# A change to a kernel

A Trainium2 kernel in raw Bass. Each change is traced through the code before it is run; then its result is given, and at the end why.

## The inputs

From the reference program:

~~~python
kernel_name = 'mk_flamingo_gated_d1_seqx_r4_15c073'
~~~

The reference program's inputs, by name, type and shape:

~~~text
x: float32 [4, 1024, 256]
ctx_1024: float32 [4, 77, 256]
fside_1xSxS2_0: float32 [1, 1024, 77]
g_xattn: float32 [1]
g_ffn: float32 [1]
L0_xattn_W1: float32 [256, 256]
L0_xattn_b1: float32 [256]
L0_xattn_W2: float32 [256, 256]
L0_xattn_b2: float32 [256]
L0_ffn_router_w: float32 [256, 8]
L0_ffn_router_b: float32 [8]
L0_ffn_w1: float32 [8, 256, 2048]
L0_ffn_w2: float32 [8, 1024, 256]
~~~

## The kernel

This version passes the check below. Parts that the changes do not touch are left out, as marked.

~~~python
from contextlib import ExitStack
import concourse.bass as bass
from concourse import mybir
FP32 = mybir.dt.float32
FP32R = mybir.dt.float32r
I32 = mybir.dt.int32
ALU = mybir.AluOpType
ACT = mybir.ActivationFunctionType
AX = mybir.AxisListType
P = 128
def flamingo_block(nc, x, ctx_kv, mask, g_xattn, g_ffn, w1, b1, w2, b2, router_w, router_b, e_w1, e_w2, out):
    B, S, D = x.shape
    KEYS = ctx_kv.shape[1]
    E, _, F2 = e_w1.shape
    F = F2 // 2
    DC = D // P
    NG = S // P
    N = B * S
    NT = N // P
    KB = B * KEYS
    EPS = 1e-5
    SCALE = float(D) ** -0.5
    ROW = D + 3
    MIN_TILES = 3
    PIECES = 3
    PW = F2
    EW = PIECES * PW
    MAXT = NT + MIN_TILES * (E - 1)
    COLS = (MAXT + 2 + 1) // 2 * 2
    HALF = 512
    HC = HALF // P
    HOT = 4
    DVE_HOT, ACT_HOT = 3, 3
    RANGES = ((0, NG // 2), (NG // 2, NG - 1), (NG - 1, NG))
    RES = 4
    XR = 4
    assert DC == 2 and F == 2 * HALF and (F // P) * D == PW and D * F2 == DC * P * PW
    x_groups = x.rearrange("b (s p) d -> s p b d", p=P)
    mask_groups = mask.rearrange("a (s p) k -> p (a s) k", p=P)
    out_rows = out.rearrange("b s d -> (b s) d")
    rows = nc.dram_tensor("residual_rows", (N, ROW), FP32).ap()
    rows_groups = rows.rearrange("(b s p) c -> s p b c", b=B, p=P)
    GATE = ROW - 1
    e_w1_pieces = e_w1.rearrange("e (k p) n -> (e k) p n", p=P)
    e_w2_pieces = e_w2.rearrange("e (c p) n -> e p c n", p=P)
    with ExitStack() as top:
        def buffers(stack, make):
            return lambda name, shape, dt=FP32: stack.enter_context(make(name, shape, dt))
        sb = buffers(top, nc.sbuf_tensor)
        def sem(name):
            return top.enter_context(nc.semaphore(name))
        w_hi = sb("w_hi", [P, 2 * EW], FP32R)
        w_lo = sb("w_lo", [P, 2 * EW], FP32R)
        staging = sb("staging", [P, PIECES * PW])
        ident = sb("ident", [P, P])
        col_of_tile = sb("col_of_tile", [P, COLS])
        tanh_g = sb("tanh_g", [P, 2])
        idx_gather = sb("idx_gather", [P, COLS], I32)
        idx_scatter = sb("idx_scatter", [P, COLS], I32)
        tables = sb("tables", [4, P], I32)
        tile_expert, tile_first, tile_piece, last_sorted = (tables[r:r + 1, :] for r in range(4))
        part1 = ExitStack()
        sb1 = buffers(part1, nc.sbuf_tensor)
        ps1 = buffers(part1, nc.psum_tensor)
        x_in = sb1("x_in", [P, XR, B, D])
        x_row = sb1("x_row", [P, 2, B, GATE])
        mask_in = sb1("mask_in", [P, NG, KEYS])
# ... lines 68 to 71 left out
        router_c = sb1("router_c", [P, DC, E])
# ... lines 73 to 104 left out
        bq_wide = sb0("bq_wide", [P, DC, P])
        router_in = sb0("router_in", [P, DC, E])
        mean_of = sb0("mean_of", [P, P])
        gates_in = sb0("gates_in", [P, 2])
        kp_t = sb0("kp_t", [P, DC, KB])
        prep.close()
        sbr = buffers(part1, nc.sbuf_tensor)
        before = sbr("before", [P, P])
# ... lines 113 to 115 left out
        expert_m8 = sbr("expert_m8", [P, E])
        token_mN = sbr("token_mN", [P, NT])
        onehot = sbr("onehot", [P, E, NT])
        work_a = sbr("work_a", [P, NT, E])
        work_b = sbr("work_b", [P, NT, E])
        best = sbr("best", [P, NT])
        first = sbr("first", [P, NT])
        gate = sbr("gate", [P, NT])
        cum = sbr("cum", [P, E * NT])
        starts = sbr("starts", [P, E + 1])
        counts_i = sbr("counts_i", [P, E], I32)
        tiles_i = sbr("tiles_i", [P, E], I32)
        tiles_f = sbr("tiles_f", [P, E])
        bounds = sbr("bounds", [P, E + 1])
        shift = sbr("shift", [P, E])
        pos_i = sbr("pos_i", [P, 3, NT], I32)
        pos_f = sbr("pos_f", [P, 2, NT])
        slot_hot_r = sbr("slot_hot", [P, NT, P], FP32R)
        slot_hot = slot_hot_r[:].bitcast(FP32)
        tile_hot = sbr("tile_hot", [P, NT, COLS], FP32R)
        part_iota = sbr("part_iota", [P, 1])
        tab_w = sbr("tab_w", [P, 2, E])
        tab_k = sbr("tab_k", [P, 3])
        tab = sbr("tab", [P, 4])
        ps_q = [ps1(f"ps_q{k}", [P, B * P]) for k in range(DC)]
        ps_x = [ps1(f"ps_x{k}", [P, B * P]) for k in range(DC)]
        ps_s = ps1("ps_s", [P, 512])
        ps_p = ps1("ps_p", [P, 512])
        ps_o = ps1("ps_o", [P, 2, D])
        ps_l = ps1("ps_l", [P, 512])
        part1.close()
        part2 = ExitStack()
        sb2 = buffers(part2, nc.sbuf_tensor)
        ps2 = buffers(part2, nc.psum_tensor)
        idx_now = sb2("idx_now", [P, 2], I32)
# ... lines 151 to 163 left out
        py = ps2("py", [P, HALF])
# ... lines 165 to 167 left out
        misc_loaded = sem("misc_loaded")
# ... lines 169 to 171 left out
        consts_ready = sem("consts_ready")
        tanh_ready = sem("tanh_ready")
        prep_pe = sem("prep_pe")
# ... lines 175 to 199 left out
        x1t_psum = sem("x1t_psum")
        x1t_ready = sem("x1t_ready")
        logits_psum = sem("logits_psum")
        logits_ready = sem("logits_ready")
        route_step = sem("route_step")
        route_pool = sem("route_pool")
        centered = sem("centered")
        gate_exp = sem("gate_exp")
        onehot_ready = sem("onehot_ready")
        ranks_psum = sem("ranks_psum")
        pos_ready = sem("pos_ready")
        gate_step = sem("gate_step")
        gate_ready = sem("gate_ready")
        gates_stored = sem("gates_stored")
        act_distance = sem("act_distance")
        act_slot_hot = sem("act_slot_hot")
        pool_slot_hot = sem("pool_slot_hot")
        tile_hot_ready = sem("tile_hot_ready")
        lists_step = sem("lists_step")
        lists_ready = sem("lists_ready")
        tables_ready = sem("tables_ready")
        w_hi_ready = sem("w_hi_ready")
        w_ready = sem("w_ready")
        idx_now_ready = sem("idx_now_ready")
        gathered = sem("gathered")
        res_ready = sem("res_ready")
        xnorm_ready = sem("xnorm_ready")
        xt_psum = sem("xt_psum")
        xhi_ready = sem("xhi_ready")
        xlo_ready = sem("xlo_ready")
        up_psum = [sem(f"up_psum{j}") for j in range(2)]
# ... lines 231 to 238 left out
        NB = NT // HOT
        W_CHUNK = PW // 2
        N_CHUNK = PIECES * PW // W_CHUNK
        block = top.enter_context(nc.Block())
        @block.sync
        def _(sp):
            def store_gates(k):
                sp.wait_ge(gate_ready, k + 1)
                with nc.allow_non_contiguous_dma(reason="one column of the rows"):
                    for g in range(*RANGES[k]):
                        sp.dma_start(rows_groups[g][:, :, GATE:ROW], gate[:, g * B:(g + 1) * B].unsqueeze(2)
                                     ).then_inc(gates_stored, 16)
            sp.dma_start(ctx_in[:], ctx_kv.rearrange("b k d -> k b d")).then_inc(proj_loaded, 16)
            sp.dma_start(w1_in[:], w1.rearrange("(c p) d -> p c d", p=P)).then_inc(proj_loaded, 16)
            sp.dma_start(w2_in[:], w2.rearrange("(c p) d -> p c d", p=P)).then_inc(proj_loaded, 16)
            with nc.allow_non_contiguous_dma(reason="small vectors"):
                sp.dma_start(b1_in[:], b1.rearrange("(c p) -> p c", p=P)).then_inc(proj_loaded, 16)
                sp.dma_start(b2_in[:], b2.rearrange("(c p) -> p c", p=P)).then_inc(proj_loaded, 16)
            sp.dma_start(x_in[:, 0], x_groups[0]).then_inc(x_loaded[0], 16)
            sp.dma_start(gates_in[:, 0:1], g_xattn.partition_broadcast(P)).then_inc(misc_loaded, 16)
            sp.dma_start(gates_in[:, 1:2], g_ffn.partition_broadcast(P)).then_inc(misc_loaded, 16)
            sp.dma_start(mask_in[:], mask_groups).then_inc(misc_loaded, 16)
            sp.dma_start(router_in[:], router_w.rearrange("(c p) e -> p c e", p=P)).then_inc(misc_loaded, 16)
            sp.dma_start(router_b_all[:], router_b.partition_broadcast(P)).then_inc(misc_loaded, 16)
            for g in range(1, XR):
                sp.dma_start(x_in[:, g], x_groups[g]).then_inc(x_loaded[g], 16)
            for k in range(DC):
                if k:
                    sp.wait_ge(piece_loaded, 16 * k)
                sp.dma_start(staging[:, k * PW:(k + 1) * PW], e_w1_pieces[k]).then_inc(piece_loaded, 16)
            sp.wait_ge(piece_loaded, 16 * DC)
            sp.dma_start(staging[:, DC * PW:EW].rearrange("p (c n) -> p c n", n=D), e_w2_pieces[0]).then_inc(piece_loaded, 16)
            for g in range(NG):
                if g + XR < NG:
                    sp.wait_ge(x1_ready, 2 * (g + 1))
                    sp.dma_start(x_in[:, g % XR], x_groups[g + XR]).then_inc(x_loaded[g % XR], 16)
                sp.wait_ge(rstd2_ready, g + 1)
                sp.dma_start(rows_groups[g][:, :, 0:GATE], x_row[:, g % 2]).then_inc(rows_stored[g % 2], 16)
                if g == NG - 2:
                    store_gates(0)
            store_gates(1)
            store_gates(2)
            for p in range(PIECES, E * PIECES):
                e, k = divmod(p, PIECES)
                sp.wait_ge(w_ready, p + 1 - PIECES)
                sp.wait_ge(piece_loaded, 16 * p)
                at = staging[:, k * PW:(k + 1) * PW]
                if k < DC:
                    sp.dma_start(at, e_w1_pieces[e * DC + k]).then_inc(piece_loaded, 16)
                else:
                    sp.dma_start(at.rearrange("p (c n) -> p c n", n=D), e_w2_pieces[e]).then_inc(piece_loaded, 16)
        @block.gpsimd
        def _(pool):
            step = [0]
            def link(instruction):
                step[0] += 1
                instruction.then_inc(pool_step, 1)
                pool.wait_ge(pool_step, step[0])
            link(nc.gpsimd.memset(ident[:], 0.0))
            nc.gpsimd.affine_select(out=ident[:], in_=ident[:], compare_op=ALU.not_equal, fill=1.0, base=0,
                                    pattern=[[-1, P]], channel_multiplier=1).then_inc(consts_ready, 1)
            nc.gpsimd.memset(mean_of[:], 1.0 / D)
            nc.gpsimd.memset(minus_half[:], -0.5).then_inc(consts_ready, 1)
            def norm1(g):
                r = g % 2
                pool.wait_ge(mv1_ready, g + 1)
                if g >= 2:
                    pool.wait_ge(masked_ready, g - 1)
                link(nc.gpsimd.tensor_scalar(var_eps[:, 0, r], mv1[:, r, :, 1], EPS, None, ALU.add))
                nc.gpsimd.tensor_tensor(out=rstd1[:, r], in0=var_eps[:, 0, r], in1=minus_half[:],
                                        op=ALU.pow).then_inc(rstd1_ready, 1)
            def mask1(g):
                if g == 0:
                    pool.wait_ge(misc_loaded, 80)
                    pool.wait_ge(bias_ready, 1)
                if g >= 2:
                    pool.wait_ge(masked_ready, g - 1)
                nc.gpsimd.tensor_tensor(out=mask_c[:, g % 2], in0=bias_c[:].rearrange("p (b k) -> p b k", b=B),
                                        in1=mask_in[:, g:g + 1, :].to_broadcast([P, B, KEYS]),
                                        op=ALU.add).then_inc(mask_c_ready, 1)
            def norm2(g):
                r = g % 2
                pool.wait_ge(mv2_ready, g + 1)
                link(nc.gpsimd.tensor_scalar(var_eps[:, 1, r], mv2[:, r, :, 1], EPS, None, ALU.add))
                link(nc.gpsimd.tensor_tensor(out=rstd2[:, g], in0=var_eps[:, 1, r], in1=minus_half[:], op=ALU.pow))
                nc.gpsimd.tensor_copy(x_row[:, r, :, D + 1], rstd2[:, g])
                nc.gpsimd.tensor_tensor(out=x_row[:, r, :, D], in0=mv2[:, r, :, 0], in1=rstd2[:, g],
                                        op=ALU.mult).then_inc(rstd2_ready, 1)
            def low0(c):
                pool.wait_ge(w_hi_ready, c + 1)
                at = slice(c * W_CHUNK, (c + 1) * W_CHUNK)
                lo = nc.gpsimd.tensor_tensor(out=w_lo[:, at], in0=staging[:, at], in1=w_hi[:, at].bitcast(FP32),
                                             op=ALU.subtract)
                if c % 2:
                    lo.then_inc(w_ready, 1)
            rstep = [0]
            def rlink(instruction):
                rstep[0] += 1
                instruction.then_inc(route_pool, 1)
                pool.wait_ge(route_pool, rstep[0])
            def routing_constants():
# ... lines 340 to 343 left out
                nc.gpsimd.memset(ones_wide[:], 1.0)
                nc.gpsimd.iota(part_iota[:], [[0, 1]], base=0, channel_multiplier=1, allow_small_or_imprecise_dtypes=True)
                nc.gpsimd.iota(slot_iota[:], [[1, P]], base=0, channel_multiplier=0, allow_small_or_imprecise_dtypes=True)
                nc.gpsimd.iota(expert_m8[:], [[1, E]], base=-E, channel_multiplier=0, allow_small_or_imprecise_dtypes=True)
                nc.gpsimd.iota(token_mN[:].rearrange("p (g b) -> p g b", b=B), [[P, NG], [S, B]], base=-N,
                               channel_multiplier=1, allow_small_or_imprecise_dtypes=True)
                nc.gpsimd.iota(col_of_tile[:], [[1, COLS]], base=0, channel_multiplier=0,
                               allow_small_or_imprecise_dtypes=True).then_inc(consts_ready, 1)
            norm1(0)
            mask1(0)
            for i in range(1, NG + 2):
                if i < NG:
                    norm1(i)
                    mask1(i)
                if 0 <= i - 2 < NG:
                    norm2(i - 2)
                if 0 <= i - 2 < N_CHUNK:
                    low0(i - 2)
                if i == NG // 2:
                    routing_constants()
            pool.wait_ge(pos_ready, 1)
            pool.wait_ge(consts_ready, 3)
            for n in range(DVE_HOT + ACT_HOT, NB):
                for t in range(n * HOT, (n + 1) * HOT):
                    last = nc.gpsimd.tensor_scalar(slot_hot_r[:, t], slot_iota[:], pos_f[:, 1, t:t + 1], None, ALU.is_equal)
                last.then_inc(pool_slot_hot, 1)
            pool.wait_ge(lists_ready, 2)
            pool.wait_ge(tables_ready, 1)
            for i in range(2):
                pool.wait_ge(rows_stored[i], 16 * (NG // 2))
            pool.wait_ge(gates_stored, 16 * NG)
            last_tile = pool.value_load(last_sorted[:, 0:1], min_val=E * MIN_TILES - 1, max_val=MAXT - 1)
            total = pool.snap(last_tile + 1)
            def last_row(t):
                return N - 1 if isinstance(t, int) else pool.snap((t >> 6) + (N - 1))
            def gather(t, now):
                nc.gpsimd.tensor_copy(idx_now[:, 0:1], idx_gather[:, bass.ds(t, 1)]).then_inc(idx_now_ready, 1)
                pool.wait_ge(idx_now_ready, now + 1)
                pool.indirect_dma_start(x_sorted[:], None, rows, bass.IndirectOffsetOnAxis(ap=idx_now[:, 0:1], axis=0),
                                        bounds_check=last_row(t), oob_is_err=False).then_inc(gathered, 16)
            def scatter(t, now):
                pool.wait_ge(out_ready, t + 2)
                nc.gpsimd.tensor_copy(idx_now[:, 1:2], idx_scatter[:, bass.ds(t, 1)]).then_inc(idx_now_ready, 1)
                pool.wait_ge(idx_now_ready, now + 1)
                pool.indirect_dma_start(out_rows, bass.IndirectOffsetOnAxis(ap=idx_now[:, 1:2], axis=0), out_tile[:],
                                        None, bounds_check=last_row(t), oob_is_err=False).then_inc(scattered, 16)
            def low_part(t):
                piece = pool.value_load(tile_piece[:, bass.ds(t, 1)], min_val=0, max_val=E * PIECES - 1)
                with pool.If(piece > 0):
                    src = pool.snap((piece % PIECES) * PW)
                    dst = pool.snap(((piece // PIECES) & 1) * EW + src)
                    pool.wait_ge(w_hi_ready, piece + (N_CHUNK - PIECES + 1))
                    nc.gpsimd.tensor_tensor(out=w_lo[:, bass.ds(dst, PW)], in0=staging[:, bass.ds(src, PW)],
                                            in1=w_hi[:, bass.ds(dst, PW)].bitcast(FP32), op=ALU.subtract).then_inc(w_ready, 1)
            for t in range(3):
                if t:
                    pool.wait_ge(xnorm_ready, t)
                    pool.wait_ge(res_ready, t)
                gather(t, t)
            low_part(0)
            with pool.Fori(1, total) as t:
                pool.wait_ge(xnorm_ready, t + 2)
                pool.wait_ge(res_ready, t + 2)
                gather(t + 2, t * 2 + 1)
                scatter(t - 1, t * 2 + 2)
                low_part(t)
            scatter(last_tile, total * 2 + 1)
            pool.wait_ge(gathered, total * 16 + 32)
            pool.wait_ge(scattered, total * 16)
        @block.scalar
        def _(act):
            act.wait_ge(misc_loaded, 80)
            nc.scalar.activation(tanh_g[:], gates_in[:], ACT.Tanh).then_inc(tanh_ready, 1)
            act.wait_ge(prep_pe, 1)
            nc.scalar.copy(w2_t[:], ps_q[0][:].rearrange("p (c d) -> p c d", c=DC)).then_inc(prep_sb, 1)
            act.wait_ge(prep_pe, 2)
            nc.scalar.copy(ctx_t[:, 0], ps_x[0][:, 0:KB]).then_inc(prep_sb, 1)
            act.wait_ge(prep_pe, 4)
            nc.scalar.copy(m_t[:], ps_p[:].rearrange("p (c d) -> p c d", c=DC)).then_inc(mt_ready, 1)
            act.wait_ge(prep_pe, 6)
            act.wait_ge(prep_dve, 4)
            nc.scalar.activation(kp_t[:, 0], ps_q[0][:, 0:KB], ACT.Identity, bias=bq[:, 0:1]).then_inc(prep_sb, 1)
            act.wait_ge(prep_pe, 8)
            nc.scalar.mul(keys_t[:, 0], ps_x[0][:, 0:KB], SCALE).then_inc(prep_sb, 1)
            def high0(c):
                if c % 2 == 0:
                    act.wait_ge(piece_loaded, 16 * (c // 2 + 1))
                at = slice(c * W_CHUNK, (c + 1) * W_CHUNK)
                nc.scalar.copy(w_hi[:, at], staging[:, at]).then_inc(w_hi_ready, 1)
            def copy_xt(g):
                act.wait_ge(xt1_psum, g + 1)
                if g:
                    act.wait_ge(scores_psum, g)
                for k in range(DC):
                    last = nc.scalar.copy(x_t[:, k], ps_q[k][:])
                last.then_inc(xt1_ready, 1)
            def copy_pt(g):
                act.wait_ge(pt_psum, g + 1)
                if g:
                    act.wait_ge(attn_psum, 2 * g)
                nc.scalar.copy(probs_t[:], ps_p[0:KEYS, :]).then_inc(pt_ready, 1)
            def copy_x1t(g):
                act.wait_ge(x1t_psum, g + 1)
                if g:
                    act.wait_ge(logits_psum, g)
                for k in range(DC):
                    last = nc.scalar.copy(x1_t[:, k], ps_x[k][:])
                last.then_inc(x1t_ready, 1)
            def softmax(g):
                r = g % 2
                act.wait_ge(max_ready, g + 1)
                if g >= 2:
                    act.wait_ge(pt_psum, g - 1)
                    act.wait_ge(inv_ready, g - 1)
                for b in range(B):
                    last = nc.scalar.activation(probs[:, r, b], masked[:, b], ACT.Exp, bias=neg_max[:, r, b:b + 1],
                                                accum_out=prob_sum[:, r, b:b + 1])
                last.then_inc(probs_ready, 1)
            def exp_logits(k):
                act.wait_ge(centered, k + 1)
                ts = slice(RANGES[k][0] * B, RANGES[k][1] * B)
                nc.scalar.activation(work_b[:, ts], work_b[:, ts], ACT.Exp).then_inc(gate_exp, 1)
# ... lines 466 to 481 left out
            act.wait_ge(pos_ready, 1)
            act.wait_ge(consts_ready, 3)
            for n in range(DVE_HOT, DVE_HOT + ACT_HOT):
                for t in range(n * HOT, (n + 1) * HOT):
# ... lines 486 to 488 left out
                batch = slice(n * HOT, (n + 1) * HOT)
                nc.scalar.activation(slot_hot_r[:, batch], slot_hot[:, batch], ACT.Relu, bias=ones[:, 0:1], scale=-1.0).then_inc(act_slot_hot, 1)
            act.wait_ge(tab_psum, 1)
            nc.scalar.copy(tables[:], ps_l[0:4, 0:P]).then_inc(tables_ready, 1)
# ... lines 493 to 495 left out
            def x_high(t):
                act.wait_ge(xt_psum, t + 1)
                nc.scalar.copy(xt_hi[:], px[:, 0:D].rearrange("p (k n) -> p k n", k=DC)).then_inc(xhi_ready, 1)
            def residual_copy(t):
                act.wait_ge(gathered, t * 16 + 16)
                act.wait_ge(gathered, t * 16 + 16)
                nc.scalar.copy(residual[:, bass.ds((t & (RES - 1)) * ROW, ROW)], x_sorted[:]).then_inc(res_ready, 1)
            def gate_half(t, j, start):
                act.wait_ge(up_psum[j], t + 1)
                if not start:
                    act.wait_ge(hidden_ready[j], t)
                nc.scalar.activation(silu[:, j], pa[j][:], ACT.Silu).then_inc(silu_ready[j], 1)
            def h_high(t, j, start):
                act.wait_ge(ht_psum[j], t + 1)
                if not start:
                    act.wait_ge(down_psum[j], t + j)
                nc.scalar.copy(ht_hi[:, j], ph[j][:]).then_inc(hhi_ready[j], 1)
            residual_copy(0)
            x_high(0)
            def tile(t, start):
# ... lines 516 to 519 left out
                gate_half(t, 1, start)
                piece = act.value_load(tile_piece[:, bass.ds(t, 1)], min_val=0, max_val=E * PIECES - 1)
                first = act.value_load(tile_first[:, bass.ds(t, 1)], min_val=0, max_val=MAXT)
                h_high(t, 0, start)
                with act.If(piece > 0):
# ... lines 525 to 530 left out
                h_high(t, 1, start)
            tile(0, True)
            with act.Fori(1, total) as t:
                tile(t, False)
        @block.vector
        def _(dve):
            dve.wait_ge(proj_loaded, 80)
            nc.vector.tensor_reduce(w1_mean[:, 0], w1_in[:], AX.X, ALU.add).then_inc(prep_dve, 1)
            dve.wait_ge(prep_dve, 1)
            nc.vector.tensor_scalar(w1_mean[:, 1], w1_mean[:, 0], 1.0 / D, None, ALU.mult).then_inc(prep_dve, 1)
            dve.wait_ge(prep_dve, 2)
            nc.vector.tensor_tensor(out=w1_c[:], in0=w1_in[:], in1=w1_mean[:, 1].unsqueeze(2).to_broadcast([P, DC, D]),
                                    op=ALU.subtract).then_inc(prep_dve, 1)
            dve.wait_ge(prep_pe, 2)
            nc.vector.tensor_copy(ctx_t[:, 1], ps_x[1][:, 0:KB]).then_inc(prep_sb, 1)
            dve.wait_ge(tanh_ready, 1)
            nc.vector.tensor_scalar(values[:], ctx_in[:], tanh_g[0:KEYS, 0:1], None, ALU.mult)
            dve.wait_ge(prep_pe, 3)
            nc.vector.tensor_tensor(out=router_c[:], in0=router_in[:],
                                    in1=ps_o[:, 1, 0:E].unsqueeze(1).to_broadcast([P, DC, E]), op=ALU.subtract)
            dve.wait_ge(prep_pe, 4)
            nc.vector.tensor_tensor(out=bq[:], in0=ps_l[:, 0:DC], in1=b2_in[:], op=ALU.add).then_inc(prep_dve, 1)
            dve.wait_ge(prep_dve, 4)
            nc.vector.tensor_copy(bq_wide[:], bq[:].unsqueeze(2).to_broadcast([P, DC, P])).then_inc(prep_dve, 1)
            dve.wait_ge(prep_pe, 5)
            nc.vector.tensor_copy(m_c[:], ps_s[:].rearrange("p (c d) -> p c d", c=DC)).then_inc(prep_sb, 1)
            dve.wait_ge(prep_pe, 6)
            nc.vector.tensor_scalar(kp_t[:, 1], ps_q[1][:, 0:KB], bq[:, 1:2], None, ALU.add).then_inc(prep_sb, 1)
            def last_of_preparation():
                dve.wait_ge(prep_pe, 7)
                nc.vector.tensor_scalar(bias_c[:], ps_o[:].rearrange("p a d -> p (a d)")[:, 0:KB], SCALE, None,
                                        ALU.mult).then_inc(bias_ready, 1)
                dve.wait_ge(prep_pe, 8)
                nc.vector.tensor_scalar(keys_t[:, 1], ps_x[1][:, 0:KB], SCALE, None, ALU.mult).then_inc(prep_sb, 1)
            def stats1(g):
                r = g % 2
                dve.wait_ge(x_loaded[g % XR], 16 * (g // XR + 1))
                for b in range(B):
                    last = nc.vector.bn_stats(bn1[:, r, b], x_in[:, g % XR, b])
                last.then_inc(bn1_ready, 1)
                dve.wait_ge(bn1_ready, g + 1)
                if g >= 2:
                    dve.wait_ge(rstd1_ready, g - 1)
                for b in range(B):
                    last = nc.vector.bn_aggr(mv1[:, r, b], bn1[:, r, b])
                last.then_inc(mv1_ready, 1)
            def mask_and_max(g):
# ... lines 578 to 583 left out
                for b in range(B):
                    last = nc.vector.scalar_tensor_tensor(out=masked[:, b], in0=ps_s[:, b * KEYS:(b + 1) * KEYS],
                                                          scalar=rstd1[:, r, b:b + 1], in1=mask_c[:, r, b],
                                                          op0=ALU.mult, op1=ALU.add)
                last.then_inc(masked_ready, 1)
                dve.wait_ge(masked_ready, g + 1)
                nc.vector.tensor_reduce(neg_max[:, r], masked[:], AX.X, ALU.max, negate=True).then_inc(max_ready, 1)
            def invert_sums(g):
                r = g % 2
                dve.wait_ge(probs_ready, g + 1)
                nc.vector.reciprocal(prob_inv[:, r], prob_sum[:, r]).then_inc(inv_ready, 1)
                dve.wait_ge(inv_ready, g + 1)
            def add_attention(g, half):
                r = g % 2
                dve.wait_ge(attn_psum, 2 * g + half + 1)
                if half == 0 and g >= 2:
                    dve.wait_ge(rows_stored[r], 16 * (g // 2))
                    dve.wait_ge(x1t_psum, g - 1)
                for b in range(2 * half, 2 * half + 2):
                    last = nc.vector.scalar_tensor_tensor(out=x_row[:, r, b, 0:D], in0=ps_o[:, b % 2],
                                                          scalar=prob_inv[:, r, b:b + 1], in1=x_in[:, g % XR, b],
                                                          op0=ALU.mult, op1=ALU.add)
                last.then_inc(x1_ready, 1)
# ... lines 607 to 618 left out
            def keep_logits(g):
                dve.wait_ge(logits_psum, g + 1)
                nc.vector.tensor_copy(logits[:, g * B:(g + 1) * B], ps_l[:, 0:B * E].rearrange("p (b e) -> p b e", b=B)
                                      ).then_inc(logits_ready, 1)
            gstep = [0]
            def glink(instruction):
                gstep[0] += 1
                instruction.then_inc(gate_step, 1)
                dve.wait_ge(gate_step, gstep[0])
            def choose(k):
# ... lines 629 to 631 left out
                def over_experts(v):
                    return v.unsqueeze(2).to_broadcast([P, n, E])
                def over_tiles(v):
                    return v.unsqueeze(1).to_broadcast([P, n, E])
# ... lines 636 to 641 left out
                nc.vector.tensor_tensor(out=work_b[:, ts], in0=logits[:, ts], in1=over_experts(best[:, ts]),
                                        op=ALU.subtract).then_inc(centered, 1)
                glink(nc.vector.tensor_tensor(out=work_a[:, ts], in0=logits[:, ts], in1=over_experts(best[:, ts]), op=ALU.is_equal))
                dve.wait_ge(consts_ready, 3)
                glink(nc.vector.tensor_tensor(out=work_a[:, ts], in0=work_a[:, ts], in1=over_tiles(expert_m8[:]), op=ALU.mult))
                glink(nc.vector.tensor_reduce(first[:, ts], work_a[:, ts], AX.X, ALU.min))
                nc.vector.tensor_tensor(out=onehot[:, :, ts].rearrange("p e t -> p t e"), in0=over_tiles(expert_m8[:]),
                                        in1=over_experts(first[:, ts]), op=ALU.is_equal).then_inc(onehot_ready, 1)
            def gates(k):
                ts = slice(RANGES[k][0] * B, RANGES[k][1] * B)
                dve.wait_ge(gate_exp, k + 1)
                dve.wait_ge(onehot_ready, k + 1)
                glink(nc.vector.tensor_reduce(best[:, ts], work_b[:, ts], AX.X, ALU.add))
                glink(nc.vector.reciprocal(first[:, ts], best[:, ts]))
                nc.vector.tensor_scalar(gate[:, ts], first[:, ts], tanh_g[:, 1:2], None, ALU.mult).then_inc(gate_ready, 1)
            stats1(0)
            last_of_preparation()
# ... lines 659 to 681 left out
            step = [0]
            def link(instruction):
                step[0] += 1
                instruction.then_inc(route_step, 1)
                dve.wait_ge(route_step, step[0])
# ... lines 687 to 695 left out
            link(nc.vector.tensor_tensor_scan(bounds[:, 1:E + 1], ones_wide[:, 0:E], tiles_f[:], 0.0, ALU.mult, ALU.add))
            link(nc.vector.scalar_tensor_tensor(out=shift[:], in0=bounds[:, 0:E], scalar=float(P), in1=starts[:, 0:E],
                                                op0=ALU.mult, op1=ALU.subtract))
            wa = work_a[:].rearrange("p t e -> p (t e)")
            wa_et = wa.rearrange("p (e t) -> p e t", t=NT)
            nc.vector.tensor_scalar(tab_w[:, 0], bounds[:, 0:E], part_iota[:], None, ALU.is_le)
            link(nc.vector.tensor_tensor(out=wa, in0=cum[:], in1=ps_q[1][:, 0:E * NT], op=ALU.subtract))
            nc.vector.tensor_tensor(out=tab_w[:, 1], in0=tab_w[:, 0], in1=bounds[:, 0:E], op=ALU.mult)
            link(nc.vector.tensor_tensor(out=cum[:], in0=wa, in1=ps_q[0][:, 0:E * NT], op=ALU.add))
            nc.vector.tensor_reduce(tab_k[:, 0:1], tab_w[:, 0], AX.X, ALU.add)
            nc.vector.tensor_reduce(tab[:, 1:2], tab_w[:, 1], AX.X, ALU.max)
            link(nc.vector.tensor_tensor(out=wa_et, in0=cum[:].rearrange("p (e t) -> p e t", t=NT),
                                         in1=shift[:].unsqueeze(2).to_broadcast([P, E, NT]), op=ALU.add))
            nc.vector.tensor_tensor(out=tab_k[:, 1:2], in0=part_iota[:], in1=tab[:, 1:2], op=ALU.subtract)
            link(nc.vector.tensor_tensor(out=wa_et, in0=wa_et, in1=onehot[:], op=ALU.mult))
            nc.vector.scalar_tensor_tensor(out=tab_k[:, 2:3], in0=tab_k[:, 0:1], scalar=float(PIECES),
                                           in1=tab_k[:, 1:2], op0=ALU.mult, op1=ALU.add)
            link(nc.vector.tensor_reduce(first[:], wa_et.rearrange("p e t -> p t e"), AX.X, ALU.add))
            nc.vector.scalar_tensor_tensor(out=tab_k[:, 2:3], in0=tab_k[:, 1:2], scalar=float(PIECES),
                                           in1=tab_k[:, 2:3], op0=ALU.is_lt, op1=ALU.mult)
            nc.vector.tensor_scalar(tab[:, 0:1], tab_k[:, 0:1], -1.0, None, ALU.add)
            link(nc.vector.tensor_copy(pos_i[:, 0], first[:]))
            nc.vector.tensor_scalar(pos_i[:, 1], pos_i[:, 0], 7, None, ALU.arith_shift_right)
            link(nc.vector.tensor_scalar(pos_i[:, 2], pos_i[:, 0], P - 1, None, ALU.bitwise_and))
            nc.vector.tensor_copy(pos_f[:], pos_i[:, 1:3]).then_inc(pos_ready, 1)
            nc.vector.tensor_scalar(tab[:, 3:4], bounds[:, E:E + 1], -1.0, None, ALU.add)
            nc.vector.scalar_tensor_tensor(out=tab[:, 2:3], in0=tab_k[:, 2:3], scalar=float(E * PIECES),
                                           in1=tab_k[:, 2:3], op0=ALU.is_lt, op1=ALU.mult).then_inc(tab_ready, 1)
            dve.wait_ge(pos_ready, 1)
            for n in range(NB):
                batch = slice(n * HOT, (n + 1) * HOT)
                if n < DVE_HOT:
                    nc.vector.tensor_tensor(out=slot_hot_r[:, batch], in0=slot_iota[:].unsqueeze(1).to_broadcast([P, HOT, P]),
                                            in1=pos_f[:, 1, batch].unsqueeze(2).to_broadcast([P, HOT, P]), op=ALU.is_equal)
                for t in range(n * HOT, (n + 1) * HOT):
                    last = nc.vector.tensor_scalar(tile_hot[:, t], col_of_tile[:], pos_f[:, 0, t:t + 1], token_mN[:, t:t + 1],
                                                   ALU.is_equal, ALU.mult)
                last.then_inc(tile_hot_ready, 1)
            dve.wait_ge(lists_step, 1)
            nc.vector.tensor_scalar(idx_gather[:], ps_s[:, 0:COLS], float(N), float(N - 1), ALU.add, ALU.min).then_inc(lists_ready, 1)
            nc.vector.tensor_scalar(idx_scatter[:], ps_s[:, 0:COLS], float(N), None, ALU.add).then_inc(lists_ready, 1)
            dve.wait_ge(lists_ready, 2)
            dve.wait_ge(tables_ready, 1)
            last_tile = dve.value_load(last_sorted[:, 0:1], min_val=E * MIN_TILES - 1, max_val=MAXT - 1)
            total = dve.snap(last_tile + 1)
            def norm(t):
                dve.wait_ge(gathered, t * 16 + 16)
                if not (isinstance(t, int) and t == 0):
                    dve.wait_ge(xt_psum, t)
                nc.vector.tensor_scalar(x_norm[:], x_sorted[:, 0:D], x_sorted[:, D + 1:D + 2], x_sorted[:, D:D + 1],
                                        ALU.mult, ALU.subtract).then_inc(xnorm_ready, 1)
            def x_low(t):
                dve.wait_ge(xhi_ready, t + 1)
                nc.vector.tensor_tensor(out=xt_lo[:], in0=px[:, 0:D].rearrange("p (k n) -> p k n", k=DC),
                                        in1=xt_hi[:].bitcast(FP32), op=ALU.subtract).then_inc(xlo_ready, 1)
            def multiply(t, j, start):
                dve.wait_ge(silu_ready[j], t + 1)
                if not start:
                    dve.wait_ge(ht_psum[j], t)
                nc.vector.tensor_tensor(out=hidden[:, j], in0=pg[j][:], in1=silu[:, j], op=ALU.mult
                                        ).then_inc(hidden_ready[j], 1)
            def h_low(t, j):
                dve.wait_ge(hhi_ready[j], t + 1)
                nc.vector.tensor_tensor(out=ht_lo[:, j], in0=ph[j][:], in1=ht_hi[:, j].bitcast(FP32),
                                        op=ALU.subtract).then_inc(hlo_ready[j], 1)
            def finish(t):
                if not (isinstance(t, int) and t == 0):
                    dve.wait_ge(scattered, t * 16)
                dve.wait_ge(down_psum[1], t + 2)
                nc.vector.scalar_tensor_tensor(out=out_tile[:], in0=py[:, 0:D], scalar=residual[:, bass.ds((t & (RES - 1)) * ROW + GATE, 1)],
                                               in1=residual[:, bass.ds((t & (RES - 1)) * ROW, D)], op0=ALU.mult,
                                               op1=ALU.add).then_inc(out_ready, 1)
            def tile(t, start):
                multiply(t, 0, start)
                norm(t + 1)
                x_low(t + 1)
                multiply(t, 1, start)
                h_low(t, 0)
                if not start:
                    finish(t - 1)
                h_low(t, 1)
            dve.sem_inc(out_ready, 1)
            norm(0)
            x_low(0)
            tile(0, True)
            tile(1, False)
            with dve.Fori(2, total) as t:
                tile(t, False)
            finish(last_tile)
        @block.tensor
        def _(pe):
            mm = nc.tensor.matmul
            pe.wait_ge(proj_loaded, 80)
            pe.wait_ge(consts_ready, 1)
            for k in range(DC):
                for oc in range(DC):
                    last = nc.tensor.transpose(ps_q[0][:, k * D + oc * P:k * D + (oc + 1) * P],
                                               w2_in[:, oc, k * P:(k + 1) * P], ident[:])
            last.then_inc(prep_pe, 1)
            for dc in range(DC):
                for b in range(B):
                    last = nc.tensor.transpose(ps_x[dc][:, b * KEYS:(b + 1) * KEYS], ctx_in[:, b, dc * P:(dc + 1) * P],
                                               ident[0:KEYS, 0:KEYS])
            last.then_inc(prep_pe, 1)
            pe.wait_ge(misc_loaded, 80)
            pe.wait_ge(consts_ready, 2)
            for k in range(DC):
                last = mm(ps_o[:, 1, 0:E], mean_of[:], router_in[:, k], start=k == 0, stop=k == DC - 1)
            last.then_inc(prep_pe, 1)
            pe.wait_ge(prep_sb, 3)
            for oc in range(DC):
                for k in range(DC):
                    mm(ps_l[:, oc:oc + 1], w2_t[:, k, oc * P:(oc + 1) * P], b1_in[:, k:k + 1], start=k == 0,
                       stop=k == DC - 1)
            for dc in range(DC):
                for k in range(DC):
                    last = mm(ps_p[:, dc * D:(dc + 1) * D], w1_in[:, k, dc * P:(dc + 1) * P], w2_t[:, k], start=k == 0,
                              stop=k == DC - 1)
            last.then_inc(prep_pe, 1)
            pe.wait_ge(prep_dve, 3)
            for oc in range(DC):
                for k in range(DC):
                    last = mm(ps_s[:, oc * D:(oc + 1) * D], w2_t[:, k, oc * P:(oc + 1) * P], w1_c[:, k], start=k == 0,
                              stop=k == DC - 1)
            last.then_inc(prep_pe, 1)
            pe.wait_ge(mt_ready, 1)
            for oc in range(DC):
                for k in range(DC):
                    last = mm(ps_q[oc][:, 0:KB], m_t[:, k, oc * P:(oc + 1) * P], ctx_t[:, k], start=k == 0, stop=k == DC - 1)
            last.then_inc(prep_pe, 1)
            pe.wait_ge(prep_sb, 6)
            pe.wait_ge(prep_dve, 5)
            for k in range(DC):
                last = mm(ps_o[:].rearrange("p a d -> p (a d)")[:, 0:KB], bq_wide[:, k], kp_t[:, k], start=k == 0,
                          stop=k == DC - 1)
            last.then_inc(prep_pe, 1)
            for dc in range(DC):
                for k in range(DC):
                    last = mm(ps_x[dc][:, 0:KB], m_c[:, k, dc * P:(dc + 1) * P], kp_t[:, k], start=k == 0, stop=k == DC - 1)
            last.then_inc(prep_pe, 1)
            def transpose_tokens(g):
                pe.wait_ge(x_loaded[g % XR], 16 * (g // XR + 1))
                if g:
                    pe.wait_ge(xt1_ready, g)
                for k in range(DC):
                    for b in range(B):
                        last = nc.tensor.transpose(ps_q[k][:, b * P:(b + 1) * P], x_in[:, g % XR, b, k * P:(k + 1) * P],
                                                   ident[:])
                last.then_inc(xt1_psum, 1)
            def transpose_probs(g):
                pe.wait_ge(probs_ready, g + 1)
                if g:
                    pe.wait_ge(pt_ready, g)
                for b in range(B):
                    last = nc.tensor.transpose(ps_p[0:KEYS, b * P:(b + 1) * P], probs[:, g % 2, b], ident[:])
                last.then_inc(pt_psum, 1)
            def transpose_x1(g):
                pe.wait_ge(x1_ready, 2 * (g + 1))
                if g:
                    pe.wait_ge(x1t_ready, g)
                for k in range(DC):
                    for b in range(B):
                        last = nc.tensor.transpose(ps_x[k][:, b * P:(b + 1) * P], x_row[:, g % 2, b, k * P:(k + 1) * P],
                                                   ident[:])
                last.then_inc(x1t_psum, 1)
            def scores(g):
                pe.wait_ge(xt1_ready, g + 1)
                if g:
                    pe.wait_ge(masked_ready, g)
                for b in range(B):
                    for k in range(DC):
                        last = mm(ps_s[:, b * KEYS:(b + 1) * KEYS], x_t[:, k, b * P:(b + 1) * P],
                                  keys_t[:, k, b * KEYS:(b + 1) * KEYS], start=k == 0, stop=k == DC - 1)
                last.then_inc(scores_psum, 1)
            def attend(g, half):
                if half == 0:
                    pe.wait_ge(pt_ready, g + 1)
                if g or half:
                    pe.wait_ge(x1_ready, 2 * g + half)
                for b in range(2 * half, 2 * half + 2):
                    last = mm(ps_o[:, b % 2], probs_t[:, b * P:(b + 1) * P], values[:, b], start=True, stop=True)
                last.then_inc(attn_psum, 1)
            def route_logits(g):
                pe.wait_ge(x1t_ready, g + 1)
                if g:
                    pe.wait_ge(logits_ready, g)
                for b in range(B):
                    for k in range(DC):
                        last = mm(ps_l[:, b * E:(b + 1) * E], x1_t[:, k, b * P:(b + 1) * P], router_c[:, k],
                                  start=k == 0, stop=k == DC - 1)
                last.then_inc(logits_psum, 1)
# ... lines 887 to 900 left out
                    route_logits(i - 3)
                if 0 <= i - 2 < NG:
                    attend(i - 2, 1)
            pe.wait_ge(onehot_ready, len(RANGES))
            pe.wait_ge(consts_ready, 3)
            hot = onehot[:].rearrange("p e t -> p (e t)")
            mm(ps_q[0][:, 0:E * NT], before[:], hot, start=True, stop=True)
            mm(ps_q[1][:, 0:E * NT], ones[:], hot, start=True, stop=True).then_inc(ranks_psum, 1)
            pe.wait_ge(tab_ready, 1)
            nc.tensor.transpose(ps_l[0:4, 0:P], tab[:], ident[:]).then_inc(tab_psum, 1)
            for n in range(NB):
                if n >= DVE_HOT + ACT_HOT:
                    pe.wait_ge(pool_slot_hot, n + 1 - DVE_HOT - ACT_HOT)
                elif n >= DVE_HOT:
                    pe.wait_ge(act_slot_hot, n + 1 - DVE_HOT)
                pe.wait_ge(tile_hot_ready, n + 1)
                for t in range(n * HOT, (n + 1) * HOT):
                    last = mm(ps_s[:, 0:COLS], slot_hot_r[:, t], tile_hot[:, t], start=t == 0, stop=t == NT - 1)
            last.then_inc(lists_step, 1)
            pe.wait_ge(lists_ready, 2)
            pe.wait_ge(tables_ready, 1)
            last_tile = pe.value_load(last_sorted[:, 0:1], min_val=E * MIN_TILES - 1, max_val=MAXT - 1)
            total = pe.snap(last_tile + 1)
            def transpose_x(t):
                pe.wait_ge(xnorm_ready, t + 1)
                for k in range(DC):
                    last = nc.tensor.transpose(px[:, k * P:(k + 1) * P], x_norm[:, k * P:(k + 1) * P], ident[:])
                last.then_inc(xt_psum, 1)
            def up(t, j, slot):
                if j == 0:
                    pe.wait_ge(xlo_ready, t + 1)
                n = 0
                for k in range(DC):
                    for xt, ws in ((xt_hi, (w_hi, w_lo)), (xt_lo, (w_hi,))):
                        for w in ws:
                            for ps, col in ((pa[j], j * HALF), (pg[j], F + j * HALF)):
                                last = mm(ps[:], xt[:, k], w[:, bass.ds(slot + (k * PW + col), HALF)], start=n == 0,
                                          stop=n == 3 * DC - 1)
                            n += 1
                last.then_inc(up_psum[j], 1)
            def transpose_h(t, j, start=False):
                pe.wait_ge(hidden_ready[j], t + 1)
                if j == 0 and not start:
                    pe.wait_ge(hlo_ready[0], t)
                for c in range(HC):
                    last = nc.tensor.transpose(ph[j][:, c * P:(c + 1) * P], hidden[:, j, c * P:(c + 1) * P], ident[:])
                last.then_inc(ht_psum[j], 1)
            def down(t, j, slot):
                n = 0
                for c in range(HC):
                    for ht, ws in ((ht_hi, (w_hi, w_lo)), (ht_lo, (w_hi,))):
                        for w in ws:
                            last = mm(py[:, 0:D], ht[:, j, c * P:(c + 1) * P],
                                      w[:, bass.ds(slot + (DC * PW + (j * HC + c) * D), D)],
                                      start=j == 0 and n == 0, stop=j == 1 and n == 3 * HC - 1)
                            n += 1
                last.then_inc(down_psum[j], 1)
# ... lines 958 to 986 left out
            transpose_h(last_tile, 1)
            pe.wait_ge(hlo_ready[0], last_tile + 1)
            pe.wait_ge(out_ready, last_tile + 1)
            pe.wait_ge(w_ready, old * PIECES + PIECES)
            down(last_tile, 0, (old & 1) * EW)
            pe.wait_ge(hlo_ready[1], last_tile + 1)
            down(last_tile, 1, (old & 1) * EW)
_INS = ['x', 'ctx_1024', 'fside_1xSxS2_0', 'g_xattn', 'g_ffn', 'L0_xattn_W1', 'L0_xattn_b1', 'L0_xattn_W2',
        'L0_xattn_b2', 'L0_ffn_router_w', 'L0_ffn_router_b', 'L0_ffn_w1', 'L0_ffn_w2']
def kernel(**inputs):
# ... lines 997 to 1001 left out
    for name in _INS:
        a = np.ascontiguousarray(inputs[name])
        arrays[f"in_{name}"] = a
        args.append(nc.dram_tensor(f"in_{name}", a.shape, mybir.dt.from_np(a.dtype), kind="ExternalInput").ap())
    x = inputs["x"]
    args.append(nc.dram_tensor("out_0", x.shape, mybir.dt.from_np(np.dtype("float32")), kind="ExternalOutput").ap())
# ... lines 1008 to 1011 left out
~~~

## The check

Each version is built for the chip and then run in the instruction-level simulator with its race detector on. The run must end, and the outputs must be finite and agree with the reference within bounds. A version can fail by a data race, a semaphore race, a deadlock, NaN or inf, wrong values, a read of memory that it has not written, or a refusal by the build. The simulator fills memory that was never written with NaN and refuses most reads of bytes that still belong to an earlier tile.

## Change 1, to the kernel above

~~~diff
--- before.py
+++ after.py
@@ -32,6 +32,7 @@
     HOT = 4
     DVE_HOT, ACT_HOT = 3, 3
     RANGES = ((0, NG // 2), (NG // 2, NG - 1), (NG - 1, NG))
+    WARM = 9
     RES = 4
     XR = 4
     assert DC == 2 and F == 2 * HALF and (F // P) * D == PW and D * F2 == DC * P * PW
@@ -132,6 +133,7 @@
         pos_f = sbr("pos_f", [P, 2, NT])
         slot_hot_r = sbr("slot_hot", [P, NT, P], FP32R)
         slot_hot = slot_hot_r[:].bitcast(FP32)
+        tile_eq = x_in[:].rearrange("p r b d -> p (r b d)")[:, 0:4 * HOT * COLS].rearrange("p (a t c) -> p a t c", a=2, c=COLS)
         tile_hot = sbr("tile_hot", [P, NT, COLS], FP32R)
         part_iota = sbr("part_iota", [P, 1])
         tab_w = sbr("tab_w", [P, 2, E])
@@ -367,13 +369,13 @@
                 for t in range(n * HOT, (n + 1) * HOT):
                     last = nc.gpsimd.tensor_scalar(slot_hot_r[:, t], slot_iota[:], pos_f[:, 1, t:t + 1], None, ALU.is_equal)
                 last.then_inc(pool_slot_hot, 1)
-            pool.wait_ge(lists_ready, 2)
             pool.wait_ge(tables_ready, 1)
+            last_tile = pool.value_load(last_sorted[:, 0:1], min_val=E * MIN_TILES - 1, max_val=MAXT - 1)
+            total = pool.snap(last_tile + 1)
             for i in range(2):
                 pool.wait_ge(rows_stored[i], 16 * (NG // 2))
             pool.wait_ge(gates_stored, 16 * NG)
-            last_tile = pool.value_load(last_sorted[:, 0:1], min_val=E * MIN_TILES - 1, max_val=MAXT - 1)
-            total = pool.snap(last_tile + 1)
+            pool.wait_ge(lists_ready, 2)
             def last_row(t):
                 return N - 1 if isinstance(t, int) else pool.snap((t >> 6) + (N - 1))
             def gather(t, now):
@@ -412,13 +414,13 @@
             pool.wait_ge(scattered, total * 16)
         @block.scalar
         def _(act):
-            act.wait_ge(misc_loaded, 80)
-            nc.scalar.activation(tanh_g[:], gates_in[:], ACT.Tanh).then_inc(tanh_ready, 1)
             act.wait_ge(prep_pe, 1)
             nc.scalar.copy(w2_t[:], ps_q[0][:].rearrange("p (c d) -> p c d", c=DC)).then_inc(prep_sb, 1)
             act.wait_ge(prep_pe, 2)
             nc.scalar.copy(ctx_t[:, 0], ps_x[0][:, 0:KB]).then_inc(prep_sb, 1)
-            act.wait_ge(prep_pe, 4)
+            act.wait_ge(misc_loaded, 80)
+            nc.scalar.activation(tanh_g[:], gates_in[:], ACT.Tanh).then_inc(tanh_ready, 1)
+            act.wait_ge(prep_pe, 3)
             nc.scalar.copy(m_t[:], ps_p[:].rearrange("p (c d) -> p c d", c=DC)).then_inc(mt_ready, 1)
             act.wait_ge(prep_pe, 6)
             act.wait_ge(prep_dve, 4)
@@ -546,12 +548,12 @@
             dve.wait_ge(tanh_ready, 1)
             nc.vector.tensor_scalar(values[:], ctx_in[:], tanh_g[0:KEYS, 0:1], None, ALU.mult)
             dve.wait_ge(prep_pe, 3)
-            nc.vector.tensor_tensor(out=router_c[:], in0=router_in[:],
-                                    in1=ps_o[:, 1, 0:E].unsqueeze(1).to_broadcast([P, DC, E]), op=ALU.subtract)
-            dve.wait_ge(prep_pe, 4)
             nc.vector.tensor_tensor(out=bq[:], in0=ps_l[:, 0:DC], in1=b2_in[:], op=ALU.add).then_inc(prep_dve, 1)
             dve.wait_ge(prep_dve, 4)
             nc.vector.tensor_copy(bq_wide[:], bq[:].unsqueeze(2).to_broadcast([P, DC, P])).then_inc(prep_dve, 1)
+            dve.wait_ge(prep_pe, 4)
+            nc.vector.tensor_tensor(out=router_c[:], in0=router_in[:],
+                                    in1=ps_o[:, 1, 0:E].unsqueeze(1).to_broadcast([P, DC, E]), op=ALU.subtract)
             dve.wait_ge(prep_pe, 5)
             nc.vector.tensor_copy(m_c[:], ps_s[:].rearrange("p (c d) -> p c d", c=DC)).then_inc(prep_sb, 1)
             dve.wait_ge(prep_pe, 6)
@@ -727,10 +729,15 @@
                 if n < DVE_HOT:
                     nc.vector.tensor_tensor(out=slot_hot_r[:, batch], in0=slot_iota[:].unsqueeze(1).to_broadcast([P, HOT, P]),
                                             in1=pos_f[:, 1, batch].unsqueeze(2).to_broadcast([P, HOT, P]), op=ALU.is_equal)
-                for t in range(n * HOT, (n + 1) * HOT):
-                    last = nc.vector.tensor_scalar(tile_hot[:, t], col_of_tile[:], pos_f[:, 0, t:t + 1], token_mN[:, t:t + 1],
-                                                   ALU.is_equal, ALU.mult)
-                last.then_inc(tile_hot_ready, 1)
+                if n % 2 == 0:
+                    pair = slice(n * HOT, (n + 2) * HOT)
+                    link(nc.vector.tensor_tensor(out=tile_eq[:, n // 2 % 2],
+                                                 in0=col_of_tile[:].unsqueeze(1).to_broadcast([P, 2 * HOT, COLS]),
+                                                 in1=pos_f[:, 0, pair].unsqueeze(2).to_broadcast([P, 2 * HOT, COLS]),
+                                                 op=ALU.is_equal))
+                    nc.vector.tensor_tensor(out=tile_hot[:, pair], in0=tile_eq[:, n // 2 % 2],
+                                            in1=token_mN[:, pair].unsqueeze(2).to_broadcast([P, 2 * HOT, COLS]),
+                                            op=ALU.mult).then_inc(tile_hot_ready, 2)
             dve.wait_ge(lists_step, 1)
             nc.vector.tensor_scalar(idx_gather[:], ps_s[:, 0:COLS], float(N), float(N - 1), ALU.add, ALU.min).then_inc(lists_ready, 1)
             nc.vector.tensor_scalar(idx_scatter[:], ps_s[:, 0:COLS], float(N), None, ALU.add).then_inc(lists_ready, 1)
@@ -785,8 +792,10 @@
         @block.tensor
         def _(pe):
             mm = nc.tensor.matmul
+            pe.wait_ge(consts_ready, 1)
+            for _ in range(WARM):
+                mm(ps_p[:, 0:P], ident[:], ident[:], start=True, stop=True)
             pe.wait_ge(proj_loaded, 80)
-            pe.wait_ge(consts_ready, 1)
             for k in range(DC):
                 for oc in range(DC):
                     last = nc.tensor.transpose(ps_q[0][:, k * D + oc * P:k * D + (oc + 1) * P],
@@ -797,11 +806,6 @@
                     last = nc.tensor.transpose(ps_x[dc][:, b * KEYS:(b + 1) * KEYS], ctx_in[:, b, dc * P:(dc + 1) * P],
                                                ident[0:KEYS, 0:KEYS])
             last.then_inc(prep_pe, 1)
-            pe.wait_ge(misc_loaded, 80)
-            pe.wait_ge(consts_ready, 2)
-            for k in range(DC):
-                last = mm(ps_o[:, 1, 0:E], mean_of[:], router_in[:, k], start=k == 0, stop=k == DC - 1)
-            last.then_inc(prep_pe, 1)
             pe.wait_ge(prep_sb, 3)
             for oc in range(DC):
                 for k in range(DC):
@@ -811,6 +815,11 @@
                 for k in range(DC):
                     last = mm(ps_p[:, dc * D:(dc + 1) * D], w1_in[:, k, dc * P:(dc + 1) * P], w2_t[:, k], start=k == 0,
                               stop=k == DC - 1)
+            last.then_inc(prep_pe, 1)
+            pe.wait_ge(misc_loaded, 80)
+            pe.wait_ge(consts_ready, 2)
+            for k in range(DC):
+                last = mm(ps_o[:, 1, 0:E], mean_of[:], router_in[:, k], start=k == 0, stop=k == DC - 1)
             last.then_inc(prep_pe, 1)
             pe.wait_ge(prep_dve, 3)
             for oc in range(DC):
~~~

### Trace

1. The diff, hunk by hunk.
   - `WARM = 9` is a new constant.
   - `tile_eq` is a new FP32 view over `x_in`, shaped [P, 2, 8, COLS].
   - gpsimd: the `lists_ready` wait moves below the `last_sorted` load and the `rows_stored` and `gates_stored` waits.
   - scalar: the tanh activation moves below the `w2_t` and `ctx_t` copies. The wait before `m_t` goes from `prep_pe` 4 to 3.
   - vector: `bq` and `bq_wide` now come before `router_c`. `router_c` waits for `prep_pe` 4, and `bq` waits for 3.
   - vector: `tile_hot` is built in pairs of batches through `tile_eq`, and `tile_hot_ready` rises by 2 per pair.
   - tensor: nine warm matmuls write `ps_p`, and the `consts_ready` wait comes first.
   - tensor: the router mean matmul into `ps_o` moves after the `ps_l`/`ps_p` group, so those two swap `prep_pe` 3 and 4.

2. Does `tile_eq` fit in `x_in`? `x_in` holds XR·B·D = 4·B·256 floats per partition. The code handles b in halves of two, and `ps_x` holds B·P, so B = 4 and there are 4096 floats. The slice takes 4·4·COLS = 16·COLS. `last_row` uses `t >> 6` as a zero for real tiles, so COLS is near 64 or less and the slice is about 1024 floats. With a=2, t becomes 8 = 2·HOT, which matches `pair`. The shape holds.

3. Is anyone still using `x_in` when `tile_eq` is written? DMA loads of `x_in` are waited for by `stats1` through `x_loaded`. PE reads it in `transpose_tokens(g)`. DVE's `add_attention(g, half)` waits `attn_psum`, which PE raises after `scores(g)` and hence after those transposes, and matmuls complete in program order. DVE's own last read of it, in `add_attention`, lies behind many `link` waits. The reuse is ordered. Part 2 tensors may overlay these bytes, but the printed gpsimd writers there, `gather` and `scatter`, start after `lists_ready` 2, which DVE raises after all its `tile_eq` reads.

4. Does the second use of a `tile_eq` half overwrite an unread one? Pair n=0 uses half 0, n=2 half 1, n=4 half 0. Before the n=4 compare, DVE has waited through `link` for the n=2 compare, which follows the n=0 multiply on the strict FIFO vector queue. The read is over. The compare-to-multiply dependence within a pair is closed by `link(...)`, as the Trainium skill's VectorE page requires a semaphore for a same-engine read after write. `link` continues the same `step` counter on `route_step`, so its values stay matched in the printed code.

5. Is `pair` ever past the end? NB = NT/HOT = B·NG/4 = NG. The pool waits `16 * (NG // 2)` on both `rows_stored` semaphores, so NG is even and the last pair ends at NT.

6. Preparation, PE side. `prep_pe` 1 is `w2` transposes, 2 is `ctx` transposes, 3 is now `ps_l` and `ps_p`, 4 is now `ps_o`. ACT's `m_t` reads `ps_p` at 3, which is right. DVE's `bq` reads `ps_l` at 3, and `router_c` reads `ps_o` at 4; both are right. `router_in` is covered because PE waited `misc_loaded` 80 before raising 4.

7. Can preparation deadlock? PE needs `prep_sb` 3: `w2_t`, `ctx_t[0]` and `ctx_t[1]`. ACT gives two of them before the tanh, and DVE gives the third before waiting `tanh_ready`. The tanh's own wait, `misc_loaded` 80, needs only DMAs; the `prep_pe` 1 and 2 waits ahead of it on ACT are for the `w2` and `ctx` transposes, which PE raises before it waits for `prep_sb` 3. DVE then waits `prep_pe` 3, which PE reaches without DVE beyond `prep_sb` 3. PE's later `prep_dve` 3 comes from the first three DVE operations. No cycle forms.

8. `router_c` used to precede `bq_wide`, so `prep_dve` 5 covered its read of `ps_o` before PE rewrote that bank. Does the bank now lose its guard? PE also waits `prep_sb` 6 there. The increments available before `prep_pe` 8 are `w2_t`, `ctx_t[0]`, `ctx_t[1]`, `kp_t[0]`, `m_c` and `kp_t[1]`, exactly six. Thus `m_c` and `kp_t[1]` must be done, and both follow `router_c` on DVE. That wait closes it.

9. Warm matmuls write `ps_p[:, 0:P]` from `ident`, which is ready at `consts_ready` 1. Each has `start=True`, and the next writer of that bank is PE itself with `start`. No reader comes before `prep_pe` 3. The gpsimd reorder reads `last_sorted` after `tables_ready`, and `lists_ready` still comes before any gather.

10. Now the one-hot loop. Before the change each batch n wrote `slot_hot_r[:, batch]` for n < 3, then `tile_hot` of that batch, then raised `tile_hot_ready` by 1. PE's `tile_hot_ready >= n + 1` therefore covered both operands. By hand now:
    - n=0: DVE writes `slot_hot_r[:, 0:4]`, compares pair 0:8, multiplies into `tile_hot[:, 0:8]`, and `tile_hot_ready` becomes 2.
    - n=1: DVE writes `slot_hot_r[:, 4:8]`, with no increment at all.
    - n=2: DVE writes `slot_hot_r[:, 8:12]`, then the pair 8:16, and the count becomes 4.

11. PE by hand. At n=0 it waits for 1, met at 2. At n=1, because 1 < DVE_HOT, the `if n >= DVE_HOT + ACT_HOT` and `elif n >= DVE_HOT` waits are skipped, and only `pe.wait_ge(tile_hot_ready, n + 1)`, that is 2, remains. It is already met by the n=0 multiply. PE then reads `slot_hot_r[:, 4]` to `[:, 7]` in `mm(ps_s[:, 0:COLS], slot_hot_r[:, t], ...)`.

12. Does any other line order batch 1? The DVE write of `slot_hot_r[:, 4:8]` follows the increment to 2 and carries no `then_inc`. The next increment, to 4, comes only after it, and PE asks for that only at n=2 (needs 3). PE's earlier waits, `tab_ready` and `onehot_ready`, precede the loop. Nothing orders the write with the read. PE's four n=0 matmuls separate them in time, but time gives no order.

13. The remaining batches: n=2 needs 3, which is met at 4, after the slot write for n=2. n=3 to 5 have `act_slot_hot`, and later ones `pool_slot_hot`. Pair increments reach NB in total, so PE does not stall. `lists_step` is still reached.

14. Forecast: the fault is the unordered DVE write and PE read of `slot_hot_r[:, 4:8]`, present on every schedule because no semaphore links them, whether or not the timing happens to give old bytes. Old bytes would yield wrong lists on a chip. No build refusal or deadlock was found in the printed lines.

Verdict before the run: it fails with a data race (chance of passing: 4 in 100).

### Result

The version failed with a data race.

~~~text
RaceCondition: Single-core race (core 0)
READ(slot_hot) without proper synchronization with prior op WRITE(slot_hot) which is DVE instruction #293, but this READ is only synchronized with DVE instructions through #292.
Prior Instruction I-1383 : DVE TensorTensor out=[dt.float32r@slot_hot_set+512:[[4096, 128], [1, 512]]] in=[dt.float32@slot_iota_set:[[128, 128], [0, 4], [1, 128]], dt.float32@pos_f_set+36:[[64, 128], [1, 4], [0, 128]]] op=AluOpType.is_equal 
Current Instruction I-2004 :  PE Matmult wait:S[tile_hot_ready]>=2 out=[dt.float32@ps_s_set:[[512, 128], [1, 56]]] in=[dt.float32r@tile_hot_set+224:[[1792, 128], [1, 56]], dt.float32r@slot_hot_set+512:[[4096, 128], [1, 128]]] start_tensor_calc=False stop_tensor_calc=False tile_size=(128, 128) tile_position=(0, 0) 
  Fi
~~~

## Trying a fix

Steps 10 to 12 found this: DVE #293 is batch 1's write of `slot_hot` at byte offset 512, token tile 1 of the [P, 128] float blocks only if counted from a shifted base, so rather tile 512/128 = 4 in elements; PE's `tile_hot_ready` >= 2 reaches only #292, the pair's multiply.

~~~diff
--- before.py
+++ after.py
@@ -730,6 +730,6 @@
                     nc.vector.tensor_tensor(out=slot_hot_r[:, batch], in0=slot_iota[:].unsqueeze(1).to_broadcast([P, HOT, P]),
                                             in1=pos_f[:, 1, batch].unsqueeze(2).to_broadcast([P, HOT, P]), op=ALU.is_equal)
-                if n % 2 == 0:
-                    pair = slice(n * HOT, (n + 2) * HOT)
+                if n % 2:
+                    pair = slice((n - 1) * HOT, (n + 1) * HOT)
                     link(nc.vector.tensor_tensor(out=tile_eq[:, n // 2 % 2],
                                                  in0=col_of_tile[:].unsqueeze(1).to_broadcast([P, 2 * HOT, COLS]),
~~~

At n=1 both slot writes now precede the multiply of pair 0:8 that raises `tile_hot_ready` to 2; the slot write of n=2 precedes the raise to 4 at n=3. NB is even, so all tiles are built and the count still ends at NB; `n // 2 % 2` still alternates halves. What remains is a fault that the race hid, chiefly in the `x_in` overlay or the moved preparation, where the trace's orderings hold. Chance of passing: 90 in 100.

The patched version passed the check.

The run confirms that the two changed lines close the race in the simulator; the patched version was not run on a chip. It cures the fault and keeps the paired build. PE's batch 0 now also waits behind batch 1's slot write, an overlap given up. The cause's "byte offset 512" is false: the message counts elements, so 512/128 = 4 is the tile.

## Why change 1 failed

The deciding rule, from the code and the message, is that PE may read `slot_hot_r` only behind a wait whose count needs an increment made at or after the DVE write. In the passing kernel the slot write of each batch with n < `DVE_HOT` preceded that batch's own increment on the same queue, so `n + 1` covered both operands.

A chip would be exposed too: the Trainium skill's architecture page says engines run in parallel and meet only through semaphores. Stale one-hot rows would give wrong index lists; not run.

The trace in hindsight. Steps 10 to 12 decided it, and they hold. Step 2 rested on a guess from `t >> 6` that COLS is near 64 or less; the message shows 56, so the slice is 16·56 = 896 of 4096 floats, and the shape closes as traced. The message's row of 4096 elements gives NT = 32 and NB = 8, which bears out step 13: four increments of 2. The patched version keeps the `tile_eq` alias, the warm matmuls and the reordered preparation, and its run raised no fault in them; no run tested any of them alone, and the pass settles nothing about the chip. Step 3 touches part 2 buffers whose lines are partly left out.

To carry over. When a change batches a producer so that one increment counts for several iterations, list every operand the old per-iteration wait covered, and check that each write made outside the batched instruction still precedes an increment the reader waits for.
